# A change to a kernel

A Trainium2 kernel in raw Bass. Each change is traced through the code before it is run; then its result is given, and at the end why.

## The inputs

The reference program's inputs, by name, type and shape:

~~~text
x: float32 [4, 1024, 256]
cond_1024: float32 [4, 256]
ctx_1024: float32 [4, 77, 256]
L0_xcond_w_ada: float32 [256, 2304]
L0_xcond_b_ada: float32 [2304]
L0_xcond_w_qkv: float32 [256, 768]
L0_xcond_b_qkv: float32 [768]
L0_xcond_w_so: float32 [256, 256]
L0_xcond_b_so: float32 [256]
L0_xcond_w_q: float32 [256, 256]
L0_xcond_b_q: float32 [256]
L0_xcond_w_kv: float32 [256, 512]
L0_xcond_b_kv: float32 [512]
L0_xcond_w_co: float32 [256, 256]
L0_xcond_b_co: float32 [256]
L0_xcond_w_m1: float32 [256, 2048]
L0_xcond_b_m1: float32 [2048]
L0_xcond_w_m2: float32 [1024, 256]
L0_xcond_b_m2: float32 [256]
L1_xcond_ln_gamma: float32 [256]
L1_xcond_ln_beta: float32 [256]
L1_xcond_Wq: float32 [256, 256]
L1_xcond_Wk: float32 [256, 256]
L1_xcond_Wv: float32 [256, 256]
L1_xcond_router_W: float32 [768, 3]
L1_xcond_router_b: float32 [3]
L1_xcond_e_w1: float32 [3, 768, 512]
L1_xcond_e_b1: float32 [3, 512]
L1_xcond_e_w2: float32 [3, 512, 256]
L1_xcond_e_b2: float32 [3, 256]
L1_xcond_gate_w1: float32 [768, 256]
L1_xcond_gate_b1: float32 [256]
L1_xcond_gate_w2: float32 [256, 256]
L1_xcond_gate_b2: float32 [256]
L1_xcond_out_w: float32 [256, 256]
L1_xcond_out_b: float32 [256]
~~~

## The kernel

This version passes the check below. Parts that the changes do not touch are left out, as marked.

~~~python
from contextlib import ExitStack
import concourse.bass as bass
from concourse import mybir
F32 = mybir.dt.float32
BF16 = mybir.dt.bfloat16
ALU = mybir.AluOpType
ACT = mybir.ActivationFunctionType
AX = mybir.AxisListType
P = 128
NB, L, C = 4, 1024, 256
CB = C // P
WIN, SHIFT = 128, 64
TILES = 2
UT = TILES * WIN
UNITS = L // UT
H, D = 16, 16
SLOTS, PAIR, PAR = 4, 2, 2
HPS = PAIR * PAR
LC = 77
DV = D + 1
HID = 1024
HJ = HID // P
E = 3
RH = 2 * C
RB = RH // P
W1N = E * RH + C
W1B = W1N // P
EPS0, EPS1 = 1e-6, 1e-5
KNOCKED = -3.0e38
KNOCKED_BELOW = -2.9e38
_slots = ["s0", "p0", "s1", "p1"]
_cross = ["c0", "c1", "y0", "y1"]
BANK_JOBS = [
# ... lines 34 to 36 left out
    ["ln1"] + [f"{x}{3}" for x in _slots] + ["q2"] + [f"{x}{3}" for x in _cross],
    ["v", "pv0", "pv1", "h10", "xv0", "xv1"],
    ["ln3", "m1", "m3", "m5", "m7", "h01", "h11", "h21"],
    ["m0", "m2", "m4", "m6", "ln4", "h00", "h20", "hg"],
    ["mo", "ps", "wt", "rt", "e0", "e1", "e2", "g2"],
]
JOB = {name: (bank, i + (len(jobs) if name == "h10" else 0), len(jobs))
       for bank, jobs in enumerate(BANK_JOBS) for i, name in enumerate(jobs)}
COLS = {}
# ... lines 46 to 50 left out
NCOL = _n
FIRST_ORDER = ["h00", "h01", "h10", "h11", "h20", "h21", "hg"]
TANH_ORDER = [f"m{j}" for j in range(HJ)] + FIRST_ORDER
TOPK_PER_UNIT = TILES * SLOTS * 4 * HPS
BIAS = ["so", "co", "mo", "e0", "e1", "e2", "g2"]
STEPS_A, STEPS_B = 2, 5
def topk_base(t, s):
    return (t * SLOTS + s) * 4 * HPS
def tb_of(name):
    return 1 - TANH_ORDER.index(name) % 2
def bass_pixart_experts(nc, x, cond, ctx_in, w_ada, b_ada, w_qkv, b_qkv, w_so, b_so, w_q, b_q, w_kv, b_kv,
# ... lines 62 to 66 left out
    with ExitStack() as stack:
        def sb(name, shape, dt=F32):
            return stack.enter_context(nc.sbuf_tensor(name, shape, dt))
        def sem(name):
            return stack.enter_context(nc.semaphore(name))
# ... lines 72 to 85 left out
        MT = sb("MT", [P, CB, C])
# ... lines 87 to 128 left out
        K = keys_or_knocked[:, 0:H * LC].rearrange("p (h c) -> p h c", h=H)
# ... lines 130 to 133 left out
        S = prob_or_scores[:, :].rearrange("p (t h c) -> p t h c", t=TILES, h=H)
        probT = sb("probT", [P, SLOTS, HPS, P])
        rsum = sb("rsum", [P, TILES, H])
        on, oT, q2T = xnA, hA, qT
        on2 = prob_or_scores[:, 0:TILES * C].rearrange("p (t c) -> p t c", t=TILES)
        oT2 = km[:, 0]
        Dx = sb("Dx", [P, TILES, H, LC])
# ... lines 141 to 145 left out
        gT = sb("gT", [P, HJ, UT])
        hE = gT[:, :, :].rearrange("p (a k) t -> p a k t", a=2)
        pw = sb("pw", [P, TILES, LC])
        pm = sb("pm", [P, TILES])
# ... lines 150 to 177 left out
        psum = [stack.enter_context(nc.psum_tensor(f"bank{i}", [P, 512], F32)) for i in range(8)]
# ... lines 179 to 202 left out
        def wait_full(eng, name, u):
            bank, i, n = JOB[name]
            eng.wait_ge(full[bank], u * n + (i + 1))
        def wait_drained(eng, name, u):
            bank, i, n = JOB[name]
            eng.wait_ge(drained[bank], u * n + (i + 2))
        def wait_free(eng, name, u):
            bank, i, n = JOB[name]
            eng.wait_ge(drained[bank], u * n + (i + 1))
        def alone(eng):
            eng.sem_inc(passed, 1)
        def bank_of(name):
            return psum[JOB[name][0]]
        HEADS = [(s, j, e) for s in range(SLOTS) for j in range(PAIR) for e in range(PAR)]
        def head(s, i):
            return 8 * (i // PAR) + 2 * s + i % PAR
# ... lines 219 to 222 left out
        def blocks(w):
            return w.rearrange("(k p) n -> p k n", p=P)
        def rank1(v):
            return v.rearrange("(a n) -> a n", a=1)
        ew1 = [e_w1[e].rearrange("(k p) n -> p k n", p=P) for e in range(E)]
        gw1 = blocks(gate_w1)
        def part_loads(dst, part):
            k = slice(part * CB, (part + 1) * CB)
            return [(dst[:, :, e * RH:(e + 1) * RH], ew1[e][:, k, :]) for e in range(E)] + \
                   [(dst[:, :, E * RH:W1N], gw1[:, k, :])]
        cols_loads = [(colrows[COLS[n]:COLS[n] + k, :], v.rearrange("(k p) -> k p", p=P)) for n, v, k in col_loads]
        ada_loads = [(Wada[k], w_ada[k * P:(k + 1) * P, :]) for k in range(CB)]
        def every_batch(dst, v):
            return dst, rank1(v).to_broadcast([NB, v.shape[0]])
# ... lines 237 to 246 left out
        FOLD_JOBS = ["G1", "G2", "G3", "M0", "M1", "r0", "r1", "b01", "b2", "wk", "wq", "MT", "anchor"] + \
# ... lines 248 to 275 left out
            def load_wm2():
                sp.dma_start(Wm2_g[:, :, :], blocks(w_m2)).then_inc(wm2_loaded, 16)
            def load_ctx(b):
                sp.dma_start(ctx_sb[:, :], ctx_rows[bass.ds((b & 3) * LC, LC), :]).then_inc(ctx_loaded, 16)
# ... lines 280 to 319 left out
        def _(pe):
# ... lines 321 to 433 left out
            def context_values(b):
                pe.wait_ge(readA, b * 3 + 2)
                for k in range(CB):
                    m = pe.matmul(psum[3][0:LC, 0:C], ctxT[:, k, :], Wkv[:, k, C:2 * C], start=(k == 0), stop=(k == CB - 1))
                m.then_inc(fullA, 1)
# ... lines 439 to 460 left out
            def turn(name, src, u, sem_, per):
                wait_free(pe, name, u)
                bk = bank_of(name)
                for t in range(TILES):
                    pe.wait_ge(sem_, u * per + (t + 1))
                    for f in range(CB):
                        m = pe.transpose(bk[:, f * UT + t * P:f * UT + (t + 1) * P], src[:, t, f * P:(f + 1) * P], ident[:, :])
                m.then_inc(full[JOB[name][0]], 1)
# ... lines 469 to 488 left out
            def a_turn_input(u):
                turn("ln1", xnA, u, normed[0], TILES)
# ... lines 491 to 493 left out
            def a_q(u):
                feature_major("q", Wqkv, 0, hA, u)
            def a_v(t, u):
                if t == 0:
                    wait_free(pe, "v", u)
                for k in range(CB):
                    m = pe.matmul(bank_of("v")[:, t * C:(t + 1) * C], hA[:, k, t * P:(t + 1) * P], Wqkv[:, k, 2 * C:3 * C],
                                  start=(k == 0), stop=(k == CB - 1))
                if t == TILES - 1:
                    m.then_inc(full[JOB["v"][0]], 1)
            def a_scores(t, s, u):
                if t == 0 and s == 0:
                    wait_drained(pe, "q", u)
                    wait_drained(pe, "k", u)
                wait_free(pe, f"s{t}{s}", u)
                r, w = slice(32 * s, 32 * s + 32), slice(t * P, (t + 1) * P)
                for j in range(PAIR):
                    m = pe.matmul(psum[s][:, j * PAR * P:(j + 1) * PAR * P].rearrange("p (e k) -> p e k", e=PAR), qT[r, j, w], km[r, :, j, w],
                                  start=True, stop=True)
                m.then_inc(full[s], 1)
            def a_turn_probs(t, s, u):
                pe.wait_ge(probs, u * (TILES * SLOTS) + (t * SLOTS + s + 1))
                wait_free(pe, f"p{t}{s}", u)
                for i in range(HPS):
                    m = pe.transpose(psum[s][:, i * P:(i + 1) * P], prob[:, s, i, :], ident[:, :])
                m.then_inc(full[s], 1)
            def a_values(t, s, u):
                if s == 0:
                    wait_free(pe, f"pv{t}", u)
                wait_drained(pe, f"p{t}{s}", u)
                for i in range(HPS):
                    h = head(s, i)
                    m = pe.matmul(psum[4][:, h * DV:(h + 1) * DV], probT[:, s, i, :], va[:, t, h, :], start=True, stop=True)
                if s == SLOTS - 1:
                    m.then_inc(full[4], 1)
            def a_turn_outputs(name, src, pv, u):
                wait_drained(pe, pv, u)
                wait_free(pe, name, u)
                bk = bank_of(name)
                for f in range(CB):
                    for t in range(TILES):
                        m = pe.transpose(bk[:, f * UT + t * P:f * UT + (t + 1) * P], src[:, t, f * P:(f + 1) * P], ident[:, :])
                m.then_inc(full[JOB[name][0]], 1)
            def a_project(turn_name, src, name, w, u):
                wait_free(pe, name, u)
                bias_first(name, name)
                wait_drained(pe, turn_name, u)
                token_major(name, src, w, CB)
            def a_turn_query(u):
                turn("ln2", xnA, u, normed[1], TILES)
# ... lines 544 to 562 left out
            def a_cross_values(t, s, u):
# ... lines 564 to 569 left out
                if s == SLOTS - 1:
                    m.then_inc(full[4], 1)
            def b_hidden(j, u):
                name = f"m{j}"
                if j == 0:
                    wait_drained(pe, "ln3", u)
                wait_free(pe, name, u)
                for half in range(2):
                    for k in range(CB):
                        c = half * HID + j * P
                        m = pe.matmul(bank_of(name)[:, half * UT:(half + 1) * UT], Wm1[:, k, c:c + P], hB[:, k, :],
                                      start=(k == 0), stop=(k == CB - 1))
                m.then_inc(full[JOB[name][0]], 1)
            def b_down(j, u):
                if j == 0:
                    wait_free(pe, "mo", u)
                    bias_first("mo", "mo")
                wait_drained(pe, f"m{j}", u)
                for t in range(TILES):
                    m = pe.matmul(psum[7][:, t * C:(t + 1) * C], gT[:, j, t * P:(t + 1) * P], Wm2_g[:, j, :],
                                  start=False, stop=(j == HJ - 1), skip_group_check=True)
                if j == HJ - 1:
                    m.then_inc(full[7], 1)
            def b_turn_normed(u):
                turn("ln4", xnB, u, normed[3], TILES)
# ... lines 595 to 602 left out
            def b_turn_weights(u):
                pe.wait_ge(proto_steps, u * 3 + 3)
                wait_free(pe, "wt", u)
                for t in range(TILES):
                    m = pe.transpose(bank_of("wt")[0:LC, t * P:(t + 1) * P], pw[:, t, :], ident[:, :])
                m.then_inc(full[JOB["wt"][0]], 1)
            def b_router(u):
                wait_free(pe, "rt", u)
                for t in range(TILES):
                    m = pe.matmul(psum[7][:, t * E:(t + 1) * E], wT[:, t * P:(t + 1) * P], Vp[:, W1N:W1N + E], start=True, stop=True)
                m.then_inc(full[7], 1)
            def b_first_nx(name, c0, u):
                wait_free(pe, name, u)
                for n in range(2):
                    for k in range(CB):
                        pe.matmul(bank_of(name)[:, n * UT:(n + 1) * UT], W1nx[:, k, c0 + n * P:c0 + (n + 1) * P], nxT[:, k, :],
                                  start=(n == 0 and k == 0), stop=False, skip_group_check=True)
            def b_first_evidence(name, c0, u):
                if name == FIRST_ORDER[0]:
                    wait_drained(pe, "wt", u)
                for n in range(2):
                    m = pe.matmul(bank_of(name)[:, n * UT:(n + 1) * UT], Vp[:, c0 + n * P:c0 + (n + 1) * P], wT[:, :],
                                  start=False, stop=True, skip_group_check=True)
                m.then_inc(full[JOB[name][0]], 1)
            def b_first(name, c0, u):
                b_first_nx(name, c0, u)
                b_first_evidence(name, c0, u)
            def b_second(e, blocks_, u):
                name = f"e{e}"
                for k in blocks_:
                    if k == 0:
                        wait_free(pe, name, u)
                        bias_first(name, name)
                    if k % 2 == 0:
                        pe.wait_ge(gated, u * len(FIRST_ORDER) + (2 * e + k // 2 + 1))
                    for t in range(TILES):
                        m = pe.matmul(psum[7][:, t * C:(t + 1) * C], hE[:, e % 2, k, t * P:(t + 1) * P], W2p[:, e * RB + k, :],
                                      start=False, stop=(k == RB - 1), skip_group_check=True)
                    if k == RB - 1:
                        m.then_inc(full[7], 1)
            def b_gate(u):
                wait_free(pe, "g2", u)
                bias_first("g2", "g2")
                pe.wait_ge(gated, u * len(FIRST_ORDER) + len(FIRST_ORDER))
                token_major("g2", gs, Wg2, CB)
            def first_unit(u):
                pe.wait_ge(init_read, 9)
                a_turn_input(u)
                a_k(u)
                context_turned(0)
                a_q(u)
                context_keys(0)
                a_v(0, u)
                a_v(1, u)
                context_values(0)
                pe.wait_ge(readA, 3)
                for s in range(SLOTS):
                    a_scores(0, s, u)
                fold_gates(1)
                for s in range(SLOTS):
                    a_turn_probs(0, s, u)
                fold_gates(2)
                for s in range(SLOTS):
                    a_scores(1, s, u)
                fold_gates(3)
                for s in range(SLOTS):
                    a_values(0, s, u)
                fold_mlp_gates(0)
                for s in range(SLOTS):
                    a_turn_probs(1, s, u)
                fold_mlp_gates(1)
                for s in range(SLOTS):
                    a_values(1, s, u)
                fold_router()
                a_turn_outputs("o1", on, "pv1", u)
                fold_expert_biases()
                pe.wait_ge(prepared, 1)
                pe.wait_ge(gatedA, 4)
                a_project("o1", oT, "so", Wso_g, u)
                fold_turn_qk()
                fold_qk()
                a_turn_query(u)
                a_query(u)
                for t in range(TILES):
                    for s in range(SLOTS):
                        a_cross_scores(t, s, u)
                fold_anchor()
                fold_turn_second(0)
                for s in range(SLOTS):
                    a_turn_picked(0, s, u)
                fold_second(0)
                for s in range(SLOTS):
                    a_cross_values(0, s, u)
                fold_turn_second(1)
                fold_second(1)
                fold_turn_second(2)
                for s in range(SLOTS):
                    a_turn_picked(1, s, u)
                fold_second(2)
                for s in range(SLOTS):
                    a_cross_values(1, s, u)
                a_turn_input(u + 1)
                a_turn_outputs("o2", on2, "xv1", u)
                a_project("o2", oT2, "co", Wco_g, u)
                pe.wait_ge(wb_loaded, 16 * (len(wb_loads) + len(evidence_loads)))
                pe.wait_ge(prepared_b, 1)
            def both(ua, ub, first=None, last=None):
                a_k(ua)
                if first is not None:
                    for name in ("hg", "h21", "g2"):
                        wait_drained(pe, name, ub - 1)
                    alone(pe)
                    prep_b_context(first)
                if last is not None:
                    context_turned(last)
                a_q(ua)
                if first is not None:
                    prep_b_evidence(first, 0)
                    prep_b_evidence(first, 1)
                if last is not None:
                    context_keys(last)
                a_v(0, ua)
                if first is not None:
                    prep_b_evidence(first, 2)
                    prep_b_evidence(first, 3)
                if last is not None:
                    context_values(last)
                a_scores(0, 0, ua)
                a_scores(0, 1, ua)
                a_scores(0, 2, ua)
                if first is not None:
                    pe.wait_ge(readB, first * 5 + 5)
                if last is not None:
                    pe.wait_ge(readA, last * 3 + 3)
                a_scores(0, 3, ua)
                turn("ln3", xnB, ub, normed[2], TILES)
                a_turn_probs(0, 0, ua)
                a_v(1, ua)
                b_hidden(0, ub)
                a_turn_probs(0, 1, ua)
                b_hidden(1, ub)
                a_turn_probs(0, 2, ua)
                a_turn_probs(0, 3, ua)
                a_scores(1, 0, ua)
                b_hidden(2, ub)
                a_scores(1, 1, ua)
                if first is not None:
                    pe.wait_ge(gatedB, first * HJ + HJ)
                b_down(0, ub)
                a_scores(1, 2, ua)
                a_scores(1, 3, ua)
                b_down(1, ub)
                b_hidden(3, ub)
                a_values(0, 0, ua)
                a_values(0, 1, ua)
                b_hidden(4, ub)
                a_values(0, 2, ua)
                a_values(0, 3, ua)
                b_down(2, ub)
                a_turn_probs(1, 0, ua)
                a_turn_probs(1, 1, ua)
                b_hidden(5, ub)
                a_turn_probs(1, 2, ua)
                a_turn_probs(1, 3, ua)
                a_values(1, 0, ua)
                a_values(1, 1, ua)
                b_down(3, ub)
                a_values(1, 2, ua)
                a_values(1, 3, ua)
                b_down(4, ub)
                a_turn_outputs("o1", on, "pv1", ua)
                b_down(5, ub)
                if last is not None:
                    pe.wait_ge(gatedA, last * 4 + 4)
                a_project("o1", oT, "so", Wso_g, ua)
                b_hidden(6, ub)
                b_hidden(7, ub)
                a_turn_query(ua)
                b_down(6, ub)
                a_query(ua)
                b_down(7, ub)
                for s in range(SLOTS):
                    a_cross_scores(0, s, ua)
                a_cross_scores(1, 0, ua)
                a_cross_scores(1, 1, ua)
                b_turn_normed(ub)
                a_cross_scores(1, 2, ua)
                a_cross_scores(1, 3, ua)
                b_proto_scores(ub)
                b_first_nx("h00", 0, ub)
                b_first_nx("h01", 2 * P, ub)
                b_turn_weights(ub)
                b_first_evidence("h00", 0, ub)
                b_router(ub)
                b_first_evidence("h01", 2 * P, ub)
                b_first("h10", RH, ub)
                b_second(0, (0, 1), ub)
                b_first("h11", RH + 2 * P, ub)
                b_second(0, (2, 3), ub)
                for s in range(SLOTS):
                    a_turn_picked(0, s, ua)
                b_first("h20", 2 * RH, ub)
                a_cross_values(0, 0, ua)
                a_cross_values(0, 1, ua)
                b_second(1, (0, 1), ub)
                a_cross_values(0, 2, ua)
                a_cross_values(0, 3, ua)
                b_second(1, (2, 3), ub)
                b_first("h21", 2 * RH + 2 * P, ub)
                for s in range(SLOTS):
                    a_turn_picked(1, s, ua)
                b_second(2, (0, 1), ub)
                a_cross_values(1, 0, ua)
                a_cross_values(1, 1, ua)
                b_first("hg", 3 * RH, ub)
                a_cross_values(1, 2, ua)
                a_cross_values(1, 3, ua)
                b_second(2, (2, 3), ub)
                a_turn_input(ua + 1)
                a_turn_outputs("o2", on2, "xv1", ua)
                b_gate(ub)
                a_project("o2", oT2, "co", Wco_g, ua)
            prep_weights()
            first_unit(0)
            with pe.Fori(0, NB) as b:
                both(b * UNITS + 1, b * UNITS, first=b)
                with pe.Fori(1, UNITS - 1) as r:
                    u = b * UNITS + r
                    both(u + 1, u)
                both(b * UNITS + UNITS, b * UNITS + (UNITS - 1), last=b + 1)
        @block.scalar
        def _(act):
            def copy_job(dst, name, u, view=None):
                wait_full(act, name, u)
                act.activation(dst, bank_of(name)[:, :] if view is None else view, ACT.Copy).then_inc(drained[JOB[name][0]], 1)
            def modulate(dst, name, u, scale, shift):
                wait_full(act, name, u)
                for f in range(CB):
                    i = act.activation(dst[:, f, :], bank_of(name)[:, f * UT:(f + 1) * UT], ACT.Identity,
                                       bias=shift(f), scale=scale(f))
                i.then_inc(drained[JOB[name][0]], 1)
            def add_bias(dst, name, u, c0):
                wait_full(act, name, u)
                for f in range(CB):
                    i = act.activation(dst[:, f, :], bank_of(name)[:, f * UT:(f + 1) * UT], ACT.Identity,
                                       bias=cols[:, c0 + f:c0 + f + 1])
                i.then_inc(drained[JOB[name][0]], 1)
            def a_modulate(name, u, first):
                modulate(hA, name, u, lambda f: modA[:, first + f:first + f + 1], lambda f: modA[:, first + CB + f:first + CB + f + 1])
            def a_keys(u):
                wait_full(act, "k", u)
                for e, m in enumerate((maskE, maskO)):
                    for f in range(CB):
                        i = act.activation(km[:, e, f, :], bank_of("k")[:, f * UT:(f + 1) * UT], ACT.Identity,
                                           bias=kbias[:, e, f:f + 1], scale=m[:, 0:1])
                i.then_inc(drained[JOB["k"][0]], 1)
            def a_copy_values(u):
                wait_full(act, "v", u)
                act.activation(va[:, :, :, 0:D], bank_of("v")[:, :].rearrange("p (t h d) -> p t h d", t=TILES, h=H), ACT.Copy)\
                   .then_inc(drained[JOB["v"][0]], 1)
            def a_exp(t, s, u):
                wait_drained(act, f"s{t}{s}", u)
                act.activation(prob[:, s], prob[:, s], ACT.Exp, scale=float(D) ** -0.5).then_inc(probs, 1)
            def a_copy_turned(t, s, u, kind, np_=P):
                name = f"{kind}{t}{s}"
                wait_full(act, name, u)
                act.activation(probT[0:np_, s], psum[s][0:np_, :].rearrange("p (i q) -> p i q", i=HPS), ACT.Copy)\
                   .then_inc(drained[s], 1)
            def a_copy_outputs(name, dst, u):
                copy_job(dst[:, :, :].rearrange("p f t -> p (f t)"), name, u)
            def a_copy_scores(t, s, u):
                wait_full(act, f"c{t}{s}", u)
                act.activation(S[:, t, s * HPS:(s + 1) * HPS, :], psum[s][:, 0:HPS * LC].rearrange("p (i c) -> p i c", i=HPS),
                               ACT.Copy).then_inc(drained[s], 1)
            def a_cross_exp(t, half, u):
                act.wait_ge(shifted, u * (TILES * SLOTS) + (2 * (2 * t + half) + 2))
                g = slice(half * (H // 2), (half + 1) * (H // 2))
                act.activation(Dx[:, t, g], Dx[:, t, g], ACT.Exp, scale=float(D) ** -0.5).then_inc(cross_exp, 1)
            def b_tanh_mlp(j, u):
                name = f"m{j}"
                if j == 0:
                    act.wait_ge(mixed, u + 1)
                wait_full(act, name, u)
                act.activation(tb[tb_of(name)][:, 0:UT], bank_of(name)[:, 0:UT], ACT.Tanh, bias=b1half[:, j:j + 1], scale=0.5)
                c = COLS["m1"] + j
                act.activation(gT[:, j, :], bank_of(name)[:, 0:UT], ACT.Identity, bias=cols[:, c:c + 1]).then_inc(tanh_done, 1)
            def b_tanh_first(name, dst, d0, n0, u):
                i = FIRST_ORDER.index(name)
                if i >= 2:
                    act.wait_ge(gated, u * len(FIRST_ORDER) + (i - 1))
                wait_full(act, name, u)
                for n in range(2):
                    act.activation(tb[tb_of(name)][:, n * UT:(n + 1) * UT], bank_of(name)[:, n * UT:(n + 1) * UT], ACT.Tanh,
                                   bias=betaH[:, n0 + n:n0 + n + 1], scale=0.5)
                for n in range(2):
                    o = dst[:, d0 + n, :]
                    if n == 0:
                        act.activation(o, bank_of(name)[:, 0:UT], ACT.Identity, bias=betaF[:, n0:n0 + 1]).then_inc(tanh_done, 1)
                    else:
                        act.activation(o, bank_of(name)[:, UT:2 * UT], ACT.Identity, bias=betaF[:, n0 + 1:n0 + 2])\
                           .then_inc(drained[JOB[name][0]], 1)
            def b_modulate(u):
                modulate(hB, "ln3", u, lambda f: modB[:, f:f + 1], lambda f: modB[:, CB + f:CB + f + 1])
            def b_affine(u):
                g, c = COLS["gamma"], COLS["beta"]
                modulate(nxT, "ln4", u, lambda f: cols[:, g + f:g + f + 1], lambda f: cols[:, c + f:c + f + 1])
            def b_proto_exp(u):
                wait_drained(act, "ps", u)
                act.activation(pw[:, :, :], pw[:, :, :], ACT.Exp, scale=float(C) ** -0.5).then_inc(proto_exp, 1)
            def b_copy_weights(u):
                wait_full(act, "wt", u)
                act.activation(wT[:, :], bank_of("wt")[0:LC, 0:UT], ACT.Copy).then_inc(drained[JOB["wt"][0]], 1)
            def b_route_exp(u):
                act.wait_ge(route_steps, u * 5 + 2)
                act.activation(rl[:, :, :], rl[:, :, :], ACT.Exp).then_inc(route_exp, 1)
            def b_gate_tanh(u):
                wait_full(act, "g2", u)
                act.activation(tg[:, :], psum[7][:, :], ACT.Tanh, scale=0.5).then_inc(drained[7], 1)
            def stage_a(u):
                a_modulate("ln1", u, 0)
                a_keys(u)
                a_copy_values(u)
                for s in range(SLOTS):
                    a_exp(0, s, u)
                for s in range(SLOTS):
                    a_copy_turned(0, s, u, "p")
                for s in range(SLOTS):
                    a_exp(1, s, u)
                for s in range(SLOTS):
                    a_copy_turned(1, s, u, "p")
                a_copy_outputs("o1", oT, u)
                a_modulate("ln2", u, 2 * CB)
                add_bias(q2T, "q2", u, COLS["q"])
                for t in range(TILES):
                    for s in range(SLOTS):
                        a_copy_scores(t, s, u)
                for t in range(TILES):
                    a_cross_exp(t, 0, u)
                    a_cross_exp(t, 1, u)
                    for s in range(SLOTS):
                        a_copy_turned(t, s, u, "y", LC)
                a_copy_outputs("o2", oT2, u)
            def both(ua, ub, first=None, last=None):
                if last is not None:
                    act.wait_ge(doneA, last + 1)
                a_modulate("ln1", ua, 0)
                a_keys(ua)
                a_exp(0, 0, ua)
                if first is not None:
                    act.wait_ge(doneB, first + 1)
                b_modulate(ub)
                a_exp(0, 1, ua)
                a_copy_turned(0, 0, ua, "p")
                a_exp(0, 2, ua)
                b_tanh_mlp(0, ub)
                a_exp(0, 3, ua)
                a_copy_values(ua)
                a_copy_turned(0, 1, ua, "p")
                b_tanh_mlp(1, ub)
                a_copy_turned(0, 2, ua, "p")
                a_copy_turned(0, 3, ua, "p")
                b_tanh_mlp(2, ub)
                for s in range(SLOTS):
                    a_exp(1, s, ua)
                b_tanh_mlp(3, ub)
                b_tanh_mlp(4, ub)
                a_copy_turned(1, 0, ua, "p")
                a_copy_turned(1, 1, ua, "p")
                b_tanh_mlp(5, ub)
                a_copy_turned(1, 2, ua, "p")
                a_copy_turned(1, 3, ua, "p")
                a_copy_outputs("o1", oT, ua)
                b_tanh_mlp(6, ub)
                b_tanh_mlp(7, ub)
                a_modulate("ln2", ua, 2 * CB)
                add_bias(q2T, "q2", ua, COLS["q"])
                for s in range(SLOTS):
                    a_copy_scores(0, s, ua)
                a_copy_scores(1, 0, ua)
                a_copy_scores(1, 1, ua)
                b_affine(ub)
                a_copy_scores(1, 2, ua)
                a_copy_scores(1, 3, ua)
                b_proto_exp(ub)
                b_copy_weights(ub)
                b_tanh_first("h00", hE[:, 0], 0, 0, ub)
                b_route_exp(ub)
                b_tanh_first("h01", hE[:, 0], 2, 2, ub)
                a_cross_exp(0, 0, ua)
                b_tanh_first("h10", hE[:, 1], 0, 4, ub)
                a_cross_exp(0, 1, ua)
                b_tanh_first("h11", hE[:, 1], 2, 6, ub)
                for s in range(SLOTS):
                    a_copy_turned(0, s, ua, "y", LC)
                b_tanh_first("h20", hE[:, 0], 0, 8, ub)
                a_cross_exp(1, 0, ua)
                b_tanh_first("h21", hE[:, 0], 2, 10, ub)
                a_cross_exp(1, 1, ua)
                for s in range(SLOTS):
                    a_copy_turned(1, s, ua, "y", LC)
                b_tanh_first("hg", gs, 0, 12, ub)
                a_copy_outputs("o2", oT2, ua)
                b_gate_tanh(ub)
            act.wait_ge(init_read, 1)
            act.activation(tanhT[:, :, :], cols[:, COLS["cond"]:COLS["cond"] + NB * CB].rearrange("p (b k) -> p k b", k=CB),
                           ACT.Tanh, scale=0.5).then_inc(init_tanh, 1)
            act.wait_ge(doneA, 1)
            stage_a(0)
            act.wait_ge(prepared_b, 1)
            with act.Fori(0, NB) as b:
                both(b * UNITS + 1, b * UNITS, first=b)
                with act.Fori(1, UNITS - 1) as r:
                    u = b * UNITS + r
                    both(u + 1, u)
                both(b * UNITS + UNITS, b * UNITS + (UNITS - 1), last=b + 1)
        @block.gpsimd
        def _(pool):
            def rstd_of(i, eps, u):
                pool.wait_ge(stats[i], u * 4 + 4)
                alone(pool)
                pool.tensor_scalar(vare[i][:, :], mv[i][:, :, 1], eps, None, ALU.add).then_inc(rstds[i], 1)
                pool.wait_ge(rstds[i], u * 2 + 1)
                pool.tensor_tensor(rstd[i][:, :], vare[i][:, :], neghalf[:, :], ALU.pow).then_inc(rstds[i], 1)
            def a_shift(t, s, u):
                pool.wait_ge(topk, u * TOPK_PER_UNIT + (topk_base(t, s) + HPS))
                g = slice(s * HPS, (s + 1) * HPS)
                pool.tensor_tensor(Dx[:, t, g, :], S[:, t, g, :], M1[:, t, g, 0:1].to_broadcast([P, HPS, LC]), ALU.subtract)\
                    .then_inc(shifted, 1)
            def gate_a(b):
                for n, (dst, w) in enumerate(((Wso_g, Wso), (Wco_g, Wco))):
                    for k in range(CB):
                        pool.tensor_tensor(dst[:, k, :], w[:, k, :], Gall[:, bass.ds((b & 3) * 3 + n, 1), :]
                                           .rearrange("p a c -> p (a c)"), ALU.mult).then_inc(gatedA, 1)
            def gate_b(b):
                pool.wait_ge(wm2_loaded, b * 16 + 16)
                for k in range(HJ):
                    pool.tensor_tensor(Wm2_g[:, k, :], Wm2_g[:, k, :], Gall[:, bass.ds((b & 3) * 3 + 2, 1), :]
                                       .rearrange("p a c -> p (a c)"), ALU.mult).then_inc(gatedB, 1)
            def cross(u):
                for t in range(TILES):
                    for s in range(SLOTS):
                        a_shift(t, s, u)
                        if (t, s) == (1, 1):
                            rstd_of(0, EPS0, u + 1)
            def stage_a(u):
                rstd_of(0, EPS0, u)
                rstd_of(1, EPS0, u)
                cross(u)
            def both(ua, ub, first=None, last=None):
                rstd_of(2, EPS0, ub)
                if first is not None:
                    gate_b(first)
                if last is not None:
                    wait_full(pool, "co", ub)
                    alone(pool)
                    gate_a(last)
                rstd_of(1, EPS0, ua)
                rstd_of(3, EPS1, ub)
                cross(ua)
            pool.memset(ident[:, :], 0.0).then_inc(consts, 1)
            pool.memset(maskE[:, :], 0.0).then_inc(consts, 1)
            pool.memset(maskO[:, :], 0.0).then_inc(consts, 1)
            pool.memset(neghalf[:, :], -0.5).then_inc(consts, 1)
            pool.memset(ones3[:, :], 1.0).then_inc(consts, 1)
            pool.memset(va[:, :, :, :], 1.0).then_inc(consts, 1)
            pool.memset(vc[:, :, :], 1.0).then_inc(consts, 1)
            pool.memset(bias3[:, :, :], 0.0).then_inc(consts, 1)
            pool.wait_ge(consts, 8)
            pool.affine_select(out=ident[:, :], in_=ident[:, :], compare_op=ALU.not_equal, fill=1.0, base=0,
                               pattern=[[-1, P]], channel_multiplier=1).then_inc(consts, 1)
            pool.wait_ge(consts, 9)
            pool.wait_ge(init_read, 9)
            gate_a(0)
            stage_a(0)
            pool.wait_ge(prepared_b, 1)
            with pool.Fori(0, NB) as b:
                both(b * UNITS + 1, b * UNITS, first=b)
                with pool.Fori(1, UNITS - 1) as r:
                    u = b * UNITS + r
                    both(u + 1, u)
                both(b * UNITS + UNITS, b * UNITS + (UNITS - 1), last=b + 1)
        @block.vector
        def _(dve):
            step = [0]
            def chain(i):
                step[0] += 1
                i.then_inc(dve_step, 1)
                dve.wait_ge(dve_step, step[0])
            def read_job(k, *ops):
                dve.wait_ge(init_full, k + 1)
                for o in ops[:-1]:
                    o()
                ops[-1]().then_inc(init_read, 1)
            def three_parts(np_, r0, r1):
                n = r1 - r0
                cur = rows[0:np_, r0:r1, :]
                part, rest = split_b[0:np_, 0:n, :], split[0:np_, 0:n, :]
                for p in range(3):
# ... lines 1101 to 1154 left out
            def fold_gates(b):
                read_fold(f"G{b}", lambda bk: dve.tensor_copy(Gall[:, b * 3:b * 3 + 2, :].rearrange("p g c -> p (g c)"), bk[:, :]))
# ... lines 1157 to 1175 left out
            def fold_qk():
                read_fold("MT", lambda bk: dve.tensor_copy(MT[:, :, :].rearrange("p h c -> p (h c)"), bk[:, :]))
# ... lines 1178 to 1212 left out
            def context_values(b):
                dve.wait_ge(fullA, b * 3 + 3)
                alone(dve)
                dve.tensor_copy(vc[:, :, 0:D], psum[3][0:LC, 0:C].rearrange("p (h d) -> p h d", h=H)).then_inc(readA, 1)
# ... lines 1217 to 1234 left out
            def ln_stats(i, src, u):
                for t in range(TILES):
                    dve.bn_stats(stat[i][:, t, :], src[:, t, :]).then_inc(stats[i], 1)
                dve.wait_ge(stats[i], u * 4 + 2)
                alone(dve)
                for t in range(TILES):
                    dve.bn_aggr(mv[i][:, t, :], stat[i][:, t, :]).then_inc(stats[i], 1)
# ... lines 1242 to 1253 left out
            def slot_scores(s):
                return psum[s][:, :].rearrange("p (i k) -> p i k", i=HPS)
# ... lines 1256 to 1262 left out
            def a_softmax(t, slots, u):
# ... lines 1264 to 1267 left out
                a_subtract(t, slots[-1], u)
            def a_normalise(n, name, dst, t, u):
                wait_full(dve, name, u)
                v = psum[4][:, 0:H * DV].rearrange("p (h d) -> p h d", h=H)
                dve.reciprocal(rsum[:, t, :], v[:, :, D]).then_inc(sums_inverted, 1)
                dve.wait_ge(sums_inverted, u * 4 + n + 1)
                dve.tensor_tensor(dst[:, t, :].rearrange("p (h d) -> p h d", h=H), v[:, :, 0:D],
                                  rsum[:, t, :].rearrange("p (h a) -> p h a", a=1).to_broadcast([P, H, D]), ALU.mult)\
                   .then_inc(drained[4], 1)
            def a_residual(dst, src, name, u):
                wait_full(dve, name, u)
                dve.tensor_tensor(dst[:, :, :].rearrange("p t c -> p (t c)"), src[:, :, :].rearrange("p t c -> p (t c)"),
                                  bank_of(name)[:, :], ALU.add).then_inc(drained[JOB[name][0]], 1)
            def a_topk(t, s, u, steps=(0, 1, 2, 3)):
                if 0 in steps:
                    wait_drained(dve, f"c{t}{s}", u)
                base = u * TOPK_PER_UNIT + topk_base(t, s)
                if 0 in steps:
                    alone(dve)
                def phase(n, one):
                    if n not in steps:
                        return
                    for i in range(HPS):
                        if n and i % 2 == 0:
                            dve.wait_ge(topk, base + ((n - 1) * HPS + i + 2))
                            alone(dve)
                        one(s * HPS + i).then_inc(topk, 1)
                phase(0, lambda h: dve.max(M1[:, t, h, :], S[:, t, h, :]))
                phase(1, lambda h: dve.match_replace(K[:, h, :], M1[:, t, h, :], S[:, t, h, :], KNOCKED))
                phase(2, lambda h: dve.max(M2[:, h, :], K[:, h, :]))
                phase(3, lambda h: dve.match_replace(K[:, h, :], M2[:, h, :], K[:, h, :], KNOCKED))
            def a_pick(t, half, u):
                dve.wait_ge(cross_exp, u * (TILES * 2) + (2 * t + half + 1))
                dve.wait_ge(topk, u * TOPK_PER_UNIT + topk_base(t, 2 * half + 1) + 4 * HPS)
                g = slice(half * (H // 2), (half + 1) * (H // 2))
                dve.scalar_tensor_tensor(Dx[:, t, g].rearrange("p h c -> p (h c)"), K[:, g, :].rearrange("p h c -> p (h c)"), KNOCKED_BELOW,
                                         Dx[:, t, g].rearrange("p h c -> p (h c)"), ALU.is_lt, ALU.mult).then_inc(picked, 1)
            def b_swiglu(j, u):
                name = f"m{j}"
                w = tb_of(name)
                dve.wait_ge(tanh_done, u * len(TANH_ORDER) + (TANH_ORDER.index(name) + 1))
                dve.scalar_tensor_tensor(gT[:, j, :], tb[w][:, 0:UT], 1.0, gT[:, j, :], ALU.add, ALU.mult).then_inc(half_gated, 1)
                dve.wait_ge(half_gated, u * HJ + (j + 1))
                c = COLS["m1"] + HJ + j
                dve.scalar_tensor_tensor(gT[:, j, :], bank_of(name)[:, UT:2 * UT], cols[:, c:c + 1], gT[:, j, :], ALU.add, ALU.mult)\
                   .then_inc(drained[JOB[name][0]], 1)
            def b_silu(name, dst, d0, u):
                wait_drained(dve, name, u)
                o = dst[:, d0:d0 + 2, :].rearrange("p k t -> p (k t)")
                dve.scalar_tensor_tensor(o, tb[tb_of(name)][:, :], 1.0, o, ALU.add, ALU.mult).then_inc(gated, 1)
# ... lines 1318 to 1335 left out
            def b_route_shift(u):
                wait_full(dve, "rt", u)
                v = psum[7][:, 0:TILES * E].rearrange("p (t c) -> p t c", t=TILES)
                dve.wait_ge(route_nx, u + 1)
                dve.tensor_tensor(rl[:, :, :], v, rn[:, :, :], ALU.add)\
                   .then_inc(drained[7], 1)
                wait_drained(dve, "rt", u)
                dve.tensor_reduce(rm[:, :], rl[:, :, :], AX.X, ALU.max).then_inc(route_steps, 1)
                dve.wait_ge(route_steps, u * 5 + 1)
                dve.tensor_tensor(rl[:, :, :], rl[:, :, :], rm[:, :].rearrange("p (t a) -> p t a", a=1).to_broadcast([P, TILES, E]),
                                  ALU.subtract).then_inc(route_steps, 1)
            def b_route_norm(u):
                dve.wait_ge(route_exp, u + 1)
                dve.tensor_reduce(rs[:, :], rl[:, :, :], AX.X, ALU.add).then_inc(route_steps, 1)
                dve.wait_ge(route_steps, u * 5 + 3)
                dve.reciprocal(rs[:, :], rs[:, :]).then_inc(route_steps, 1)
                dve.wait_ge(route_steps, u * 5 + 4)
                dve.tensor_tensor(rp[:, :, :], rl[:, :, :], rs[:, :].rearrange("p (t a) -> p t a", a=1).to_broadcast([P, TILES, E]),
                                  ALU.mult).then_inc(route_steps, 1)
            def b_mix(e, u):
                wait_full(dve, f"e{e}", u)
                if e == 0:
                    dve.wait_ge(route_steps, u * 5 + 5)
                    dve.wait_ge(y_stored, u * 48 + 16)
                else:
                    wait_drained(dve, f"e{e - 1}", u)
                for t in range(TILES):
                    o, v = acc[:, t, :], psum[7][:, t * C:(t + 1) * C]
                    if e == 0:
                        i = dve.tensor_scalar(o, v, rp[:, t, 0:1], None, ALU.mult)
                    else:
                        i = dve.scalar_tensor_tensor(o, v, rp[:, t, e:e + 1], o, ALU.mult, ALU.add)
                i.then_inc(drained[7], 1)
            def b_finish(u):
                wait_drained(dve, "g2", u)
                flat = lambda a: a[:, :, :].rearrange("p t c -> p (t c)")
                dve.scalar_tensor_tensor(flat(acc), tg[:, :], 1.0, flat(acc), ALU.add, ALU.mult).then_inc(mixed, 1)
                dve.wait_ge(mixed, u + 2)
                dve.tensor_tensor(flat(acc), flat(x2), flat(acc), ALU.add).then_inc(y_ready, 1)
            def a_load(u):
                dve.wait_ge(x_loaded, u * 48 + 48)
            def a_norm_input(u):
                a_load(u)
                ln_stats(0, xin, u)
            def first_unit(u):
                a_norm_input(u)
                ln_apply(0, xin, xnA, u)
                context_turned(0)
                a_bias_queries(u)
                context_keys(0)
                context_values(0)
                a_softmax(0, range(SLOTS), u)
                fold_gates(1)
                fold_gates(2)
                a_softmax(1, range(SLOTS), u)
                fold_gates(3)
                a_normalise(0, "pv0", on, 0, u)
                fold_mlp_gates(0)
                fold_mlp_gates(1)
                prep_bias_rows()
                a_normalise(1, "pv1", on, 1, u)
                wait_drained(dve, "pv1", u)
                for count in (full[4], drained[4]):
                    dve.sem_inc(count, 1)
                fold_router()
                fold_expert_biases()
                a_residual(x1, xin, "so", u)
                wait_drained(dve, "so", u)
                ln_stats(1, x1, u)
                fold_turn_qk()
                ln_apply(1, x1, xnA, u)
                fold_qk()
                three_parts(1, BIAS.index("e0"), len(BIAS))
                for s in range(SLOTS):
                    a_topk(0, s, u)
                a_pick(0, 0, u)
                a_topk(1, 0, u)
                a_pick(0, 1, u)
                fold_anchor()
                fold_turn_second(0)
                a_topk(1, 1, u)
                fold_second(0)
                a_norm_input(u + 1)
                a_topk(1, 2, u)
                wait_full(dve, "ln2", u)
                ln_apply(0, xin, xnA, u + 1)
                a_topk(1, 3, u)
                a_pick(1, 0, u)
                a_pick(1, 1, u)
                a_normalise(2, "xv0", on2, 0, u)
                fold_turn_second(1)
                fold_second(1)
                fold_turn_second(2)
                fold_second(2)
                a_normalise(3, "xv1", on2, 1, u)
                prepared_for_b()
                a_residual(x2, x1, "co", u)
                wait_drained(dve, "co", u)
            def both(ua, ub, first=None, last=None):
                if last is not None:
                    wait_drained(dve, "ln2", ub)
                    alone(dve)
                    prep_a(last)
                ln_stats(2, x2, ub)
                a_bias_queries(ua)
                if first is not None:
                    prep_b(first)
                    prep_b_context(first)
                if last is not None:
                    context_turned(last)
                ln_apply(2, x2, xnB, ub)
                if first is not None:
                    prep_b_evidence(first, 0)
                    prep_b_evidence(first, 1)
                if last is not None:
                    context_keys(last)
                if first is not None:
                    prep_b_evidence(first, 2)
                    prep_b_evidence(first, 3)
                if last is not None:
                    context_values(last)
                a_softmax(0, range(SLOTS), ua)
                b_swiglu(0, ub)
                b_swiglu(1, ub)
                a_softmax(1, (0, 1), ua)
                b_swiglu(2, ub)
                a_softmax(1, (2, 3), ua)
                b_swiglu(3, ub)
                b_swiglu(4, ub)
                a_normalise(0, "pv0", on, 0, ua)
                b_swiglu(5, ub)
                a_normalise(1, "pv1", on, 1, ua)
                a_residual(x1, xin, "so", ua)
                wait_drained(dve, "so", ua)
                ln_stats(1, x1, ua)
                b_swiglu(6, ub)
                ln_apply(1, x1, xnA, ua)
                b_swiglu(7, ub)
                a_residual(x2, x2, "mo", ub)
                wait_drained(dve, "mo", ub)
                ln_stats(3, x2, ub)
                a_topk(0, 0, ua, (0, 1))
                ln_apply(3, x2, xnB, ub)
                a_topk(0, 0, ua, (2, 3))
                a_topk(0, 1, ua, (0, 1))
                b_proto_shift(ub)
                a_topk(0, 1, ua, (2, 3))
                b_proto_norm(ub)
                a_topk(0, 2, ua)
                b_route_shift(ub)
                a_topk(0, 3, ua, (0, 1))
                b_route_norm(ub)
                a_topk(0, 3, ua, (2, 3))
                b_silu("h00", hE[:, 0], 0, ub)
                b_silu("h01", hE[:, 0], 2, ub)
                a_pick(0, 0, ua)
                a_topk(1, 0, ua)
                a_pick(0, 1, ua)
                a_topk(1, 1, ua)
                b_silu("h10", hE[:, 1], 0, ub)
                b_mix(0, ub)
                a_norm_input(ua + 1)
                b_silu("h11", hE[:, 1], 2, ub)
                a_topk(1, 2, ua)
                wait_full(dve, "ln2", ua)
                ln_apply(0, xin, xnA, ua + 1)
                a_topk(1, 3, ua)
                b_silu("h20", hE[:, 0], 0, ub)
                a_pick(1, 0, ua)
                a_pick(1, 1, ua)
                a_normalise(2, "xv0", on2, 0, ua)
                b_mix(1, ub)
                b_silu("h21", hE[:, 0], 2, ub)
                b_silu("hg", gs, 0, ub)
                b_mix(2, ub)
                a_normalise(3, "xv1", on2, 1, ua)
                b_finish(ub)
                dve.wait_ge(y_ready, ub + 1)
                a_residual(x2, x1, "co", ua)
                wait_drained(dve, "co", ua)
                alone(dve)
            prep_weights()
            first_unit(0)
            with dve.Fori(0, NB) as b:
                both(b * UNITS + 1, b * UNITS, first=b)
                with dve.Fori(1, UNITS - 1) as r:
                    u = b * UNITS + r
                    both(u + 1, u)
                both(b * UNITS + UNITS, b * UNITS + (UNITS - 1), last=b + 1)
_INS = ["x", "cond_1024", "ctx_1024"] + \
       ["L0_xcond_" + n for n in ("w_ada", "b_ada", "w_qkv", "b_qkv", "w_so", "b_so", "w_q", "b_q", "w_kv", "b_kv", "w_co", "b_co",
                                  "w_m1", "b_m1", "w_m2", "b_m2")] + \
       ["L1_xcond_" + n for n in ("ln_gamma", "ln_beta", "Wq", "Wk", "Wv", "router_W", "router_b", "e_w1", "e_b1", "e_w2", "e_b2",
                                  "gate_w1", "gate_b1", "gate_w2", "gate_b2", "out_w", "out_b")]
_OUT = (NB, L, C)
def kernel(**inputs):
    import numpy as _np
    import concourse.bacc as _bacc
    from concourse import mybir as _mybir
    from concourse.bass_utils import run_bass_kernel_spmd as _run
    nc = _bacc.Bacc("TRN2", target_bir_lowering=False, num_devices=1)
    arrays, args = {}, []
    for name in _INS:
        a = _np.ascontiguousarray(inputs[name])
        arrays[f"in_{name}_dram"] = a
        args.append(nc.dram_tensor(f"in_{name}_dram", a.shape, _mybir.dt.from_np(a.dtype), kind="ExternalInput").ap())
    args.append(nc.dram_tensor("out_dram", _OUT, _mybir.dt.float32, kind="ExternalOutput").ap())
    bass_pixart_experts(nc, *args)
    r = _run(nc, [arrays], core_ids=[0])
    return r.results[0]["out_dram"]
~~~

## The check

Each version is built for the chip and then run in the instruction-level simulator with its race detector on. The run must end, and the outputs must be finite and agree with the reference within bounds. A version can fail by a data race, a semaphore race, a deadlock, NaN or inf, wrong values, a read of memory that it has not written, or a refusal by the build. The simulator fills memory that was never written with NaN and refuses most reads of bytes that still belong to an earlier tile. The race detector takes semaphore waits and drains, with what follows from them, as order. Queue order serves between TensorE's matmuls and transposes, except in the row-tile case below; on another engine it does not order a compute instruction's write after an earlier compute instruction's read, whatever the distance. It also counts as data races, when nothing orders them, two engines on one PSUM bank and 32-partition quadrant, reads included; two matmuls from different row tiles of one tiling mode into one bank and quadrant; and two Pool instructions in which different Q7 cores both read or both write the same 16 partitions, the cores being counted from each operand's start partition. A wait on an engine's compute instruction covers its earlier compute instructions. Most reads of SBUF or PSUM bytes last written under another tensor's name are refused, padding included.

## Change 1, to the kernel above

~~~diff
--- before.py
+++ after.py
@@ -729,6 +729,7 @@
                     context_values(last)
                 a_scores(0, 0, ua)
                 a_scores(0, 1, ua)
+                a_v(1, ua)
                 a_scores(0, 2, ua)
                 if first is not None:
                     pe.wait_ge(readB, first * 5 + 5)
@@ -737,7 +738,6 @@
                 a_scores(0, 3, ua)
                 turn("ln3", xnB, ub, normed[2], TILES)
                 a_turn_probs(0, 0, ua)
-                a_v(1, ua)
                 b_hidden(0, ub)
                 a_turn_probs(0, 1, ua)
                 b_hidden(1, ub)
@@ -758,24 +758,24 @@
                 b_hidden(4, ub)
                 a_values(0, 2, ua)
                 a_values(0, 3, ua)
-                b_down(2, ub)
                 a_turn_probs(1, 0, ua)
                 a_turn_probs(1, 1, ua)
-                b_hidden(5, ub)
+                b_down(2, ub)
                 a_turn_probs(1, 2, ua)
                 a_turn_probs(1, 3, ua)
+                b_down(3, ub)
                 a_values(1, 0, ua)
                 a_values(1, 1, ua)
-                b_down(3, ub)
+                b_down(4, ub)
                 a_values(1, 2, ua)
                 a_values(1, 3, ua)
-                b_down(4, ub)
+                b_hidden(5, ub)
                 a_turn_outputs("o1", on, "pv1", ua)
-                b_down(5, ub)
                 if last is not None:
                     pe.wait_ge(gatedA, last * 4 + 4)
                 a_project("o1", oT, "so", Wso_g, ua)
                 b_hidden(6, ub)
+                b_down(5, ub)
                 b_hidden(7, ub)
                 a_turn_query(ua)
                 b_down(6, ub)
@@ -792,10 +792,11 @@
                 b_first_nx("h00", 0, ub)
                 b_first_nx("h01", 2 * P, ub)
                 b_turn_weights(ub)
+                b_first_nx("h10", RH, ub)
                 b_first_evidence("h00", 0, ub)
                 b_router(ub)
                 b_first_evidence("h01", 2 * P, ub)
-                b_first("h10", RH, ub)
+                b_first_evidence("h10", RH, ub)
                 b_second(0, (0, 1), ub)
                 b_first("h11", RH + 2 * P, ub)
                 b_second(0, (2, 3), ub)
@@ -968,10 +969,10 @@
                 b_tanh_mlp(4, ub)
                 a_copy_turned(1, 0, ua, "p")
                 a_copy_turned(1, 1, ua, "p")
-                b_tanh_mlp(5, ub)
                 a_copy_turned(1, 2, ua, "p")
                 a_copy_turned(1, 3, ua, "p")
                 a_copy_outputs("o1", oT, ua)
+                b_tanh_mlp(5, ub)
                 b_tanh_mlp(6, ub)
                 b_tanh_mlp(7, ub)
                 a_modulate("ln2", ua, 2 * CB)
@@ -996,8 +997,8 @@
                     a_copy_turned(0, s, ua, "y", LC)
                 b_tanh_first("h20", hE[:, 0], 0, 8, ub)
                 a_cross_exp(1, 0, ua)
+                a_cross_exp(1, 1, ua)
                 b_tanh_first("h21", hE[:, 0], 2, 10, ub)
-                a_cross_exp(1, 1, ua)
                 for s in range(SLOTS):
                     a_copy_turned(1, s, ua, "y", LC)
                 b_tanh_first("hg", gs, 0, 12, ub)
@@ -1463,8 +1464,8 @@
                 b_swiglu(3, ub)
                 b_swiglu(4, ub)
                 a_normalise(0, "pv0", on, 0, ua)
+                a_normalise(1, "pv1", on, 1, ua)
                 b_swiglu(5, ub)
-                a_normalise(1, "pv1", on, 1, ua)
                 a_residual(x1, xin, "so", ua)
                 wait_drained(dve, "so", ua)
                 ln_stats(1, x1, ua)
@@ -1485,8 +1486,8 @@
                 b_route_shift(ub)
                 a_topk(0, 3, ua, (0, 1))
                 b_route_norm(ub)
+                b_silu("h00", hE[:, 0], 0, ub)
                 a_topk(0, 3, ua, (2, 3))
-                b_silu("h00", hE[:, 0], 0, ub)
                 b_silu("h01", hE[:, 0], 2, ub)
                 a_pick(0, 0, ua)
                 a_topk(1, 0, ua)
@@ -1507,8 +1508,8 @@
                 b_mix(1, ub)
                 b_silu("h21", hE[:, 0], 2, ub)
                 b_silu("hg", gs, 0, ub)
+                a_normalise(3, "xv1", on2, 1, ua)
                 b_mix(2, ub)
-                a_normalise(3, "xv1", on2, 1, ua)
                 b_finish(ub)
                 dve.wait_ge(y_ready, ub + 1)
                 a_residual(x2, x1, "co", ua)
~~~

### Trace

1. Hunks in order.
- PE `a_v(1, ua)` moves before `a_scores(0, 2, ua)`: bank 4, hA, `full[4]`.
- PE: `b_down(2..5)` and `b_hidden(5)` are re-placed among `a_turn_probs(1,*)`, `a_values(1,*)`, o1 and so: banks 7, 5, 4, 0-3.
- PE: the nx half of h10 moves before `b_first_evidence("h00")`: bank 4, nxT.
- ACT: `b_tanh_mlp(5)` moves after the o1 copy: tb[0], gT[:,5], `tanh_done`.
- ACT: `a_cross_exp(1,1)` moves before tanh h21: Dx, `shifted`, `cross_exp`.
- DVE: `a_normalise(1)` moves before `b_swiglu(5)`; silu h00 before the phases (2,3) of `a_topk(0,3)`; `a_normalise(3)` before `b_mix(2)`.

2. `a_v(1)`. It has no wait of its own; `a_v(0)` already held `wait_free(pe, "v", u)`, and hA was ready for it. It writes columns 256:512 of bank 4 with its own start. Could the start harm v's first half? That group is closed, and only bits are cleared. ACT reads v from bank 4 only in `a_copy_values`, after `full[4] >= 6ua+1`, and that increment is still on the last v matmul.

3. Does `a_v(1)` now pass the `readB` wait on a bank used by `prep_b_evidence`? That body is left out. `a_v(0)` writes bank 4 before evidence 2 and 3, so v already occupies it, and the wait stands at the first bank 3 job. Nothing printed puts evidence in bank 4. ACT's write of va after full v still follows all PE reads of the previous unit's va.

4. Bank 5 and bank 6 chains. `b_hidden(5)` waits for m3 drained (swiglu 3), `b_hidden(6)` for m4, `b_hidden(7)` for m5. tb: m3, m5, m7 use tb[0]. Can ACT's m5 tanh overwrite tb[0] while swiglu 3 reads it? ACT waits full m5, PE waited drained m3, and swiglu 3 waited `half_gated` before its second op. Closed; m7 follows swiglu 5 in the same way.

5. Cycle test in the middle. PE: values(0,*), turn(1,0), turn(1,1), down 2, turn(1,2), turn(1,3), down 3, values(1,0), values(1,1), down 4, values(1,2), values(1,3), hidden 5, o1, so, hidden 6, down 5, hidden 7. `b_down(4)` needs swiglu 4, which on DVE precedes both normalises, and tanh 4, which on ACT precedes `a_copy_turned(1,0)`. Normalise 1 needs values(1,3), whose p13 copy precedes tanh 5 on ACT. pv1 free needs normalise 0. All run.

6. Then o1 needs normalise 1; ACT copies o1, then tanh 5 finds full m5, issued before o1. Swiglu 5 follows normalise 1, then residual so. `b_down(5)` needs swiglu 5 and comes after so and hidden 6. Hidden 7 needs swiglu 5; swiglu 6 needs tanh 6; `a_turn_query` needs `ln_apply(1)`, which stands behind swiglu 6 but ahead of swiglu 7. No cycle.

7. probT: ACT writes slot s for t=1 after full p1s; all four `a_values(0,*)` still precede those transposes on PE. Bank 7 holds only mo between down 0 and down 7; bias first, start=False, so the accumulation stays whole.

8. h10. JOB gives index 9 with n=6. For ub=0, ua=1 `wait_free` asks drained[4] >= 10: 1 initial, 6 in unit 0 with the added increment, then v, pv0, pv1 of unit 1, giving 10. A middle trip ua=8 asks 7*6+10=52=1+48+3. The last, ub=15, asks 100=1+96+3. Between the nx half and evidence h10 PE writes banks 6, 7 and 5, so bank 4's bits stay. nxT was already read by h00's and h01's nx parts. The evidence follows h00's, which waited for wt drained.

9. `a_cross_exp(1,1)` needs Pool's shift(1,3), hence phase 0 of `a_topk(1,3)`. On DVE that precedes silu h20 and needs neither h21 nor hg; silu h11 before it needs tanh h11, already issued. `cross_exp` counts keep their order. Tanh h21 still waits gated >= 7ub+4 for tb[0].

10. Silu h00 waits drained h00; `b_route_norm` already waited `route_exp`, which ACT issues after tanh h00. The topk phase 2 wait and `alone` travel with it.

11. Normalise 3 needs full xv1; on PE that is before `b_second(2,(2,3))`, and `b_first("hg")` ahead of it needs only h20 drained. y1 copies precede tanh hg. `b_mix(2)` keeps `wait_drained` e1 for acc. on2 overlays S of t=0, read by Pool shifts and topk; full xv1 comes after them through picks and exps. rsum[:,1] was last read in normalise 1, whose drained[4] led to h10 and on to xv1.

12. No fault found. The riskiest access is the early h10 write to bank 4 against normalise 1's reads, closed by `wait_free(pe, name, u)` in `b_first_nx`. The left-out evidence bodies remain a small doubt. The forecast is a pass.

Verdict before the run: it passes the check (chance of passing: 91 in 100).

### Result

The version passed the check.

## Why change 1 passed

A near version deadlocked:

~~~text
DeadlockException: Deadlock detected!
simulate(): machine quiescent with 45 timeline(s) still parked — deadlock:
  core 0 I-1111: parked on SemWait { wait: SyncWait { sync_type: semaphore, id: 110, ant_name: Some("drained2"), wait_mode: sem_ge_reg, wait_value: None, wait_reg: Some("PE_tmp_1108") }, receive_overhead_ns: 29 }
  core 0 I-158: parked on SemWait { wait: SyncWait { sync_type: semaphore, id: 109, ant_name: Some("drained1"), wait_mode: sem_ge_reg, wait_value: None, wait_reg: Some("SP_tmp_155") }, receive_overhead_ns: 0 }
[cut]
~~~

From that version to this one:

~~~diff
--- before.py
+++ after.py
@@ -970,8 +970,8 @@
                 a_copy_turned(1, 0, ua, "p")
                 a_copy_turned(1, 1, ua, "p")
-                b_tanh_mlp(5, ub)
                 a_copy_turned(1, 2, ua, "p")
                 a_copy_turned(1, 3, ua, "p")
                 a_copy_outputs("o1", oT, ua)
+                b_tanh_mlp(5, ub)
                 b_tanh_mlp(6, ub)
                 b_tanh_mlp(7, ub)
@@ -1465,6 +1465,6 @@
                 b_swiglu(4, ub)
                 a_normalise(0, "pv0", on, 0, ua)
+                a_normalise(1, "pv1", on, 1, ua)
                 b_swiglu(5, ub)
-                a_normalise(1, "pv1", on, 1, ua)
                 a_residual(x1, xin, "so", ua)
                 wait_drained(dve, "so", ua)
~~~

The tightest place is the order around `b_hidden(5, ub)`, which PE now issues after `a_values(1, 3, ua)`. Values for slots 2 and 3 wait for ACT's copies of the turned probabilities, so ACT must make those copies before it waits for m5. `b_tanh_mlp(5, ub)` now stands after `a_copy_turned(1, 3, ua, "p")` and the o1 copy, which keeps this right.

The near version had the tanh before `a_copy_turned(1, 2, ua, "p")`. ACT then waits at `wait_full` for m5. PE waits at `a_values(1, 2, ua)`, in `wait_drained(pe, f"p{t}{s}", u)`, for that copy, and never reaches hidden 5. The message shows PE parked on `drained2`, the semaphore of the slot 2 bank; I-1111 is likely this wait. SP's park on `drained1` is likely a consequence, but its code is left out.

The DVE hunk belongs with it. With ACT's new order alone (not run), swiglu 5 would wait for tanh 5, tanh 5 would stand behind the o1 copy, `a_turn_outputs("o1", on, "pv1", ua)` would wait for normalise 1, and normalise 1 would stand behind swiglu 5. Placing `a_normalise(1, "pv1", on, 1, ua)` first breaks that cycle.

The deciding rule comes from the code's waits and in-order queues: no wait may need an instruction queued behind it. The message agrees.

On a chip. No chip run of this version is shown, and a pass in the simulator leaves that open.

The trace in hindsight. The forecast was right. Steps 5 and 6 decided it: "whose p13 copy precedes tanh 5 on ACT" and "Swiglu 5 follows normalise 1" close both cycles. Recounted: `wait_free` for h10 asks 10, 52 and 100 at ub 0, 7 and 15, matching 1+6+3, 1+48+3 and 1+96+3; tanh h21 waits for 7ub+4.

The initial 1 in step 8 rests on left-out lines, and step 3 rests partly on the unseen evidence body; the pass settles both doubts for the simulator. Step 12 names the early h10 write as riskiest, while the near run broke at the m5 order that steps 5 and 6 had closed.

To carry over. When a producer such as `b_hidden(5)` is moved later on one in-order queue, list what now stands before it there. Then check that every queue waiting for its result first issues what those earlier instructions need, following each consumer moved in response on to its own waits.
